# A change to a kernel

A Trainium2 kernel in raw Bass. Each change is traced through the code before it is run; then its result is given, and at the end why.

## The inputs

From the reference program:

~~~python
kernel_name = 'mk_perceiver_d1_seqx_r4_77a807'
~~~

The reference program's inputs, by name, type and shape:

~~~text
x: float32 [64, 32, 256]
ctx_768: float32 [64, 257, 192]
mask_1x1xSxS2_bk0: bool [1, 1, 32, 257]
L0_xattn_ln_gamma: float32 [256]
L0_xattn_ln_beta: float32 [256]
L0_xattn_Wq: float32 [256, 1024]
L0_xattn_Wkv: float32 [192, 2048]
L0_xattn_Wo: float32 [1024, 256]
L0_xattn_bo: float32 [256]
L0_attn_ln_gamma: float32 [256]
L0_attn_ln_beta: float32 [256]
L0_attn_W_qkv: float32 [256, 768]
L0_attn_b_qkv: float32 [768]
L0_attn_W_proj: float32 [256, 256]
L0_attn_b_proj: float32 [256]
L0_ffn_W_r: float32 [256, 256]
L0_ffn_W_k: float32 [256, 256]
L0_ffn_W_v: float32 [256, 256]
L0_ffn_mu_r: float32 [256]
L0_ffn_mu_k: float32 [256]
~~~

## The kernel

This version passes the check below. Parts that the changes do not touch are left out, as marked.

~~~python
from contextlib import ExitStack
import concourse.bass as bass
from concourse import mybir
ALU = mybir.AluOpType
ACT = mybir.ActivationFunctionType
AX = mybir.AxisListType
F32 = mybir.dt.float32
F32R = mybir.dt.float32r
I32 = mybir.dt.int32
U8 = mybir.dt.uint8
P = 128
NB, NQ, DM = 64, 32, 256
NK, DC = 257, 192
NKF = 256
NH, DH = 16, 64
SH, SD = 16, 16
GB = 8
NG = NB // GB
TOK = GB * NQ
XT_TILES = TOK // P
HT = 4
NT = NH // HT
NPAIR = NH // 2
NCTX = 4
EPS = 1e-5
BIG = 3.0e38
MASKED = 1.0e30
EXP_MAX = -87.0
RSQRT_SEED = float(0x5F3759DF)
NEWTON = 3
QK = [("main", 0), ("tail", 0), ("main", 1), ("main", 2), ("tail", 1), ("main", 3)]
N_QK = 2 * len(QK)
FIRST_USE = {0: 10, 3: 12}
PE_ORDER = (
    "S0:0 S1:0 CT:1 OT0 S2:0 S3:0 OT1 LV0 S0:1 P0:0 CT:2 LV1 WO0 XT S1:1 WO1 S2:1 S3:1 P1:0 CT:3 Q0 S0:2 AC:0 T2 S1:2 "
    "P0:1 QT S2:2 S3:2 KT P1:1 S0:3 VR S1:3 AC:1 SC0 P0:2 S2:3 S3:3 P1:2 CT:4 Q1 SC1 AC:2 S0:4 S1:4 P0:3 S2:4 PT0 Q2 CT:5 "
    "PT1 P1:3 S3:4 PV AC:3 T4 CT:6 S0:5 P0:4 PJ S1:5 S2:5 Q3 P1:4 S3:5 CT:7 S0:6 AC:4 T3 S1:6 S2:6 P0:5 S3:6 S0:7 FR P1:5 "
    "S1:7 S2:7 FK AC:5 S3:7 P0:6 FV P1:6 K0 K2 AC:6 P0:7 K4 P1:7 K6 LT K8 AC:7 CT:0 K10").split()
ACT_ORDER = (
    "CU:0 S0:0 OT0 S1:0 CT:1 S2:0 OT1 LV0 CU:1 P0:0 S3:0 CT:2 LV1 XT S0:1 U0:0 S1:1 S2:1 P1:0 U1:0 CT:3 Q0 T2 S3:1 S0:2 "
    "P0:1 QT S1:2 CU:2 U0:1 KT S2:2 P1:1 AC:0 U1:1 S3:2 P0:2 S0:3 S1:3 U0:2 CU:3 CT:4 P1:2 E0 AC:1 U1:2 Q1 S2:3 S3:3 E1 "
    "S0:4 CU:4 P0:3 AC:2 PT0 S1:4 U0:3 PT1 P1:3 U1:3 S2:4 Q2 CT:5 PV T4 CT:6 S3:4 P0:4 AC:3 S0:5 U0:4 S1:5 S2:5 P1:4 CU:5 "
    "U1:4 CT:7 S3:5 Q3 S0:6 T3 M0 CU:6 S1:6 S2:6 P0:5 AC:4 S3:6 U0:5 P1:5 U1:5 EZ S0:7 FK S1:7 S2:7 AC:5 P0:6 U0:6 S3:7 "
    "CU:7 P1:6 K0 U1:6 K1 K2 K3 P0:7 AC:6 K4 K5 U0:7 P1:7 K6 K7 U1:7 K8 K9 CT:0 K10 K11 AC:7").split()
DVE_ORDER = (
    "S0:0 A0 S1:0 A1 R0:0 CL:0 CT:1 S2:0 S3:0 A2 S0:1 CL:1 A3 A4 R1:0 WO0 S1:1 CT:2 R0:1 WO1 B0 S2:1 B1 B2 B3 B4 S3:1 "
    "CT:3 R1:1 S0:2 S1:2 AC:0 S2:2 S3:2 R0:2 KM0 KM1 VR S0:3 S1:3 R1:2 CL:2 AC:1 SC0 KM2 KM3 R0:3 S2:3 CT:4 S3:3 SM0 SC1 "
    "S0:4 R1:3 SM1 S1:4 AC:2 R0:4 CL:3 CL:4 S2:4 CT:5 S3:4 S0:5 AC:3 CT:6 R1:4 PJ S1:5 C0 S2:5 C1 R0:5 C2 C3 S3:5 C4 S0:6 "
    "CT:7 AC:4 S1:6 S2:6 R1:5 M1 S3:6 CL:5 S0:7 R0:6 FR CL:6 S1:7 R1:6 S2:7 SG AC:5 R0:7 S3:7 FV K0 CL:7 K1 R1:7 K2 K3 "
    "AC:6 K4 K5 LT K6 K7 K8 K9 CT:0 AC:7 K10 K11").split()
POOL_ORDER = (
    "CT:1 N0:0 CT:2 XB N1:0 L0:0 L1:0 N0:1 N1:1 CT:3 L0:1 N0:2 L1:1 N1:2 L0:2 X1 L1:2 CT:4 N0:3 W0 N1:3 W1 N0:4 L0:3 CT:5 "
    "L1:3 N1:4 CT:6 L0:4 L1:4 N0:5 CT:7 N1:5 N0:6 L0:5 L1:5 KA LX N1:6 L0:6 N0:7 L1:6 YO N1:7 CT:0 L0:7 L1:7").split()
PE_CLOSING = (
    "OT0 OT1 WO0 WO1 T2 KT QT SC0 VR SC1 PT0 PT1 PV T4 PJ T3 FR FK FV").split()
ACT_CLOSING = (
    "OT0 OT1 T2 KT QT E0 E1 PT0 PT1 PV T4 T3 M0 EZ FK").split()
DVE_CLOSING = (
    "WO0 WO1 B0 B1 B2 B3 B4 KM0 KM1 SC0 KM2 KM3 VR SC1 SM0 SM1 PJ C0 C1 C2 C3 C4 M1 FR SG FV").split()
POOL_CLOSING = (
    "XB X1 W0 W1 KA YO").split()
SETUP = "WK0 Q0 WK1 F0 Q1 WK2 F1 Q2 WK3 F2 Q3".split()
SETUP_TRANSPOSES = [name for name in SETUP if name[0] != "Q"]
POST_NAMES = ("OT0", "OT1", "WO0", "WO1", "T2", "QT", "KT", "VR", "SC0", "SC1", "PT0", "PT1", "PV", "T4",
              "PJ", "T3", "FR", "FK", "FV")
PRE = ("XT", "Q0", "Q1", "Q2", "Q3")
FOR_PRE = PRE + ("A0", "A1", "A2", "A3", "A4") + tuple(f"K{n}" for n in range(N_QK))
OF_BATCH = ("CU", "CL", "U0", "U1", "L0", "L1", "CT", "S0", "S1", "S2", "S3", "R0", "R1", "N0", "N1", "P0", "P1", "AC")
ONCE = ("LV0", "LV1")
OF_GROUP = ("LX", "LT")
AUX = [f"CT{name[3:]}" if name[:2] == "CT" else "LT" for name in PE_ORDER if name[:2] in ("CT", "LT")]
AUX = ["CT0"] + [name for name in AUX if name != "CT0"]
CLOSING_NEEDS = {"WO0": ("OT0", "OT1"), "QT": ("T2",), "KT": ("T2",), "VR": ("T2",), "SC0": ("QT",), "PV": ("PT0", "PT1", "VR"), "T4": ("PV",),
                 "PJ": ("T4",)}
DVE_POST = ("WO0", "WO1", "VR", "SC0", "SC1", "PJ", "FR", "FV")
LOWER_ON_DVE = ("CL",)
LN_LINKS = 5 + 3 * NEWTON
def perceiver_layer(nc, x, ctx_in, mask, g1, be1, Wq, Wkv, Wo, bo, g2, be2, Wqkv, bqkv, Wproj, bproj,
                    Wr, Wk, Wv, mur, muk, out):
    with ExitStack() as es:
        def sb(name, shape, dt=F32):
            return es.enter_context(nc.sbuf_tensor(name, shape, dt))
        def sem(name):
            return es.enter_context(nc.semaphore(name))
        def psum(name):
            return es.enter_context(nc.psum_tensor(name, [P, 512], F32))
        wq = sb("wq", [P, 2, NH * DH])
        nwk = sb("nwk", [P, NPAIR, P])
# ... lines 89 to 98 left out
        G1, B1, G2, B2, MUR, MUK, MUR1, MUK1 = range(8)
# ... lines 100 to 111 left out
        cx_in = [sb(f"cx_in{r}", [P, 2, 256]) for r in range(NCTX)]
# ... lines 113 to 116 left out
        qk_t = sb("qk_t", [P, GB, NH * NQ], F32R)
        sm = sb("sm", [P, 2, NK])
        nmx = sb("nmx", [P, 2, NT])
        ssum = sb("ssum", [P, 2, NT])
        rsum = sb("rsum", [P, 2, NT])
        pr = [sb(f"pr{r}", [P, NT, NK]) for r in range(2)]
        prT = sb("prT", [P, 2, NH * NQ])
        prT_h = sb("prT_h", [P, 2, NH * NQ], F32R)
        prT_l = sb("prT_l", [P, 2, NH * NQ], F32R)
        c_h = [sb(f"c_h{r}", [P, 2, P], F32R) for r in range(2)]
        c_l = [sb(f"c_l{r}", [P, 2, P], F32R) for r in range(2)]
        lastp = sb("lastp", [P, NT, GB])
        spread = sb("spread", [P, GB, NQ])
        lvc = sb("lvc", [P, NG, DH])
        lv = sb("lv", [P, 4, 2, DH])
        acm = sb("acm", [P, NH, TOK])
        act_ = sb("act_", [P, NPAIR, TOK])
        xn = sb("xn", [P, 2, DM])
        xnT = sb("xnT", [P, 2, TOK])
        qT = sb("qT", [P, NPAIR, TOK])
# ... lines 137 to 171 left out
        probT, ac_main, ac_tail, aux, pre, post = (psum(n) for n in ("probT", "ac_main", "ac_tail", "aux", "pre", "post"))
        qk_banks = [(score[0], score[1]), (pre, post)]
        OT_BANKS = {"OT0": (post, pre), "OT1": (aux, ac_main)}
        CLOSING_BANKS = [ac_tail, probT, score[0], score[1], post, pre, aux, ac_main]
# ... lines 176 to 179 left out
        setup_full, setup_copied, left_upper = sem("setup_full"), sem("setup_copied"), sem("left_upper")
        waits_passed = sem("waits_passed")
        x_in, xres_in, stored = sem("x_in"), sem("xres_in"), sem("stored")
        ctx_loaded = [sem(f"ctx_loaded{r}") for r in range(NCTX)]
        lv_ready, col_ready = sem("lv_ready"), sem("col_ready")
        values_full, values_copied, lvc_in = sem("values_full"), sem("values_copied"), sem("lvc_in")
        aux_full, aux_free = sem("aux_full"), sem("aux_free")
        pre_full, pre_free = sem("pre_full"), sem("pre_free")
        post_full = sem("post_full")
        post_copied = {"ScalarE": sem("post_copied_act"), "VectorE": sem("post_copied_dve")}
        qk_full, qk_upper, qk_split, ctx_upper, kM_ready = (sem(n) for n in ("qk_full", "qk_upper", "qk_split", "ctx_upper", "kM_ready"))
        scores_done, scores_masked, exp_done = sem("scores_done"), sem("scores_masked"), sem("exp_done")
        recip_done, probs_ready, lastp_ready = sem("recip_done"), sem("probs_ready"), sem("lastp_ready")
        probT_full, probT_copied = sem("probT_full"), sem("probT_copied")
        prob_upper, prob_lower = sem("prob_upper"), sem("prob_lower")
        c_upper, c_lower = sem("c_upper"), sem("c_lower")
        ac_done, acm_copied, act_copied = sem("ac_done"), sem("acm_copied"), sem("act_copied")
        ln_link = [sem(f"ln_link{n}") for n in range(3)]
        ln_ready = [sem(f"ln_ready{n}") for n in range(3)]
        xb_ready, x1b_ready, smx_ready = sem("xb_ready"), sem("x1b_ready"), sem("smx_ready")
        sexp_done, ssum_done, srecip_done, p2_ready = sem("sexp_done"), sem("ssum_done"), sem("srecip_done"), sem("p2_ready")
        half_mixed, mixed = sem("half_mixed"), sem("mixed")
        ka_ready, er_exp, er_one, r_ready = sem("ka_ready"), sem("er_exp"), sem("er_one"), sem("r_ready")
        y_ready = sem("y_ready")
        x_rows = x.rearrange("b n c -> (b n) c")
        out_rows = out.rearrange("b n c -> (b n) c")
        def token_rows(t, g):
            return t[bass.ds(g * TOK, TOK), :].rearrange("(a p) c -> p a c", p=P)
        def after(eng, s, value):
            if isinstance(value, int) and value <= 0:
                return
            eng.wait_ge(s, value)
        def alone(eng):
            eng.sem_inc(waits_passed)
        def nth(jobs, name, g):
            return g * len(jobs) + list(jobs).index(name) + 1
        def in_order(mine, g):
            order, closing = mine
            return [name for name in (closing if g == NG - 1 else order) if name in POST_NAMES]
        def post_count(mine, name, g):
            jobs = in_order(mine, g)
            return g * len(jobs) + jobs.index(name) + 1
        PE_POST = (PE_ORDER, PE_CLOSING)
        ACT_POST = tuple([name for name in order if name not in DVE_POST] for order in (ACT_ORDER, ACT_CLOSING))
        DVE_POST_JOBS = tuple([name for name in order if name in DVE_POST] for order in (DVE_ORDER, DVE_CLOSING))
        def issued(name, g):
            return post_count(PE_POST, name, g)
        def copied(name, g):
            if g < 0:
                return post_copied["ScalarE"], 0
            if name in DVE_POST:
                return post_copied["VectorE"], post_count(DVE_POST_JOBS, name, g)
            return post_copied["ScalarE"], post_count(ACT_POST, name, g)
        def post_bank(name, g):
            if g == NG - 1:
                return CLOSING_BANKS[closing_place(name) % len(CLOSING_BANKS)]
            return post
        def ot_banks(name, g):
            if g == NG - 1:
                return OT_BANKS[name]
            return post, pre
        def closing_place(name):
            return [n for n in in_order(PE_POST, NG - 1) if n not in OT_BANKS].index(name)
        def closing_before(name):
            n = closing_place(name) - len(CLOSING_BANKS)
            if n >= 0:
                return [x for x in in_order(PE_POST, NG - 1) if x not in OT_BANKS][n]
            return {-4: "OT0", -3: "OT0", -2: "OT1", -1: "OT1"}.get(n)
# ... lines 248 to 256 left out
                        own = g
                    else:
                        own = g + 1 if name in FOR_PRE else g - 1
                    if 0 <= own < NG:
                        yield name, own, int(j) if j else None
            for name in closing:
                yield name, NG - 1, None
        def context_lower(eng, g, j):
            eng.wait_ge(c_upper, g * GB + j + 1)
            eng.tensor_tensor(c_l[j % 2][:], cx_in[j % NCTX][:, :, 0:P], c_h[j % 2][:], ALU.subtract).then_inc(c_lower, 1)
        def prob_lower_part(eng, g, j, half):
            n = 2 * (g * GB + j) + half + 1
            eng.wait_ge(prob_upper, n)
            cut = slice(half * 256, (half + 1) * 256)
            eng.tensor_tensor(prT_l[:, :, cut], prT[:, :, cut], prT_h[:, :, cut], ALU.subtract).then_inc(prob_lower, 1)
        def lower_parts(eng, name, g, j, mine):
            if not mine:
                return
            if name == "CL":
                context_lower(eng, g, j)
            else:
                prob_lower_part(eng, g, j, int(name[1]))
        es.enter_context(nc.allow_non_contiguous_dma(reason="per-channel vectors, one element to a partition"))
        block = es.enter_context(nc.Block())
        N_WEIGHTS, N_STAGED_FFN, N_SMALL, N_SETUP, N_ZEROED = 8, 3, 7, 8, 4
        @block.sync
        def _(sp):
            def load_ctx(b, slot):
                rows = ctx_in[bass.ds(b, 1), 0:NKF, :].rearrange("o (k p) c -> p (o k) c", p=P)
                sp.dma_start(cx_in[slot][:, :, 0:DC], rows).then_inc(ctx_loaded[slot], 16)
                sp.dma_start(cx_in[slot][:, :, DC:256], rows[:, :, P:DC]).then_inc(ctx_loaded[slot], 16)
            def column(v):
                return v.rearrange("(k p) -> p k", p=P)
            sp.dma_start(xn[:], token_rows(x_rows, 0)).then_inc(x_in, 16)
            sp.dma_start(wq[:], Wq.rearrange("(k p) n -> p k n", p=P)).then_inc(wq_in, 16)
            sp.dma_start(wk_main, Wkv[0:P, 0:NH * DH]).then_inc(wk_staged, 16)
            sp.dma_start(wk_tail, Wkv[P:DC, 0:NH * DH]).then_inc(wk_staged, 16)
            sp.dma_start(left_in[:, 0:DC], ctx_in[:, NKF, :]).then_inc(wk_staged, 16)
            sp.dma_start(left_in[:, DC:256], ctx_in[:, NKF, P:DC]).then_inc(wk_staged, 16)
            for n, v in ((G1, g1), (B1, be1), (G2, g2), (B2, be2), (MUR, mur), (MUK, muk)):
                sp.dma_start(cols[:, n, :], column(v)).then_inc(small_in, 16)
# ... lines 298 to 314 left out
            def store(g):
                sp.wait_ge(y_ready, g + 1)
                sp.dma_start(token_rows(out_rows, g), yo[:]).then_inc(stored, 16)
            def load_residual(g):
                after(sp, y_ready, g)
                sp.dma_start(xb[:], token_rows(x_rows, g)).then_inc(xres_in, 16)
            def spread_last_values():
                sp.wait_ge(values_copied, 2)
                for h in range(NH):
                    row = ((h % 4) * 4 + h // 4) * GB
                    sp.dma_start(lvc[row:row + GB], last_values[:, h * DH:(h + 1) * DH]).then_inc(lvc_in, 16)
            def group(g, has_pre, has_post):
                if has_pre:
                    sp.wait_ge(pre_full, nth(PRE, "XT", g))
                    sp.dma_start(xn[:], token_rows(x_rows, g + 1)).then_inc(x_in, 16)
                if has_post:
# ... lines 331 to 344 left out
        def _(pool):
# ... lines 346 to 356 left out
            def columns(b, name):
                after(pool, scores_done, (b - 1) * NT)
                alone(pool)
                r = int(name[2]) % 2
                pool.tensor_copy(cT_h[r][:, :, NKF], left_h[:, :, bass.ds(b, 1)].rearrange("p k o -> p (k o)"))
                pool.tensor_copy(cT_l[r][:, :, NKF], left_l[:, :, bass.ds(b, 1)].rearrange("p k o -> p (k o)")).then_inc(col_ready, 1)
            def spread_values(g):
                if g == 0:
                    pool.wait_ge(lvc_in, 16 * NH)
                after(pool, post_full, issued("OT1", g - 1))
                alone(pool)
                own = keep[:].rearrange("p t e -> p (t e)").unsqueeze(2).broadcast_to([P, 8, DH])
                mine = lvc[:, bass.ds(g, 1), :].broadcast_to([P, 8, DH])
                pool.tensor_tensor(lv[:].rearrange("p t e d -> p (t e) d"), mine, own, ALU.mult).then_inc(lv_ready, 1)
# ... lines 371 to 383 left out
            def job(name, g):
# ... lines 385 to 402 left out
                elif name == "YO":
                    pool.wait_ge(*copied("FV", g))
                    after(pool, stored, 16 * g)
                    pool.tensor_tensor(yo[:], er, x2[:], ALU.add).then_inc(y_ready, 1)
            def run():
                for name, g, j in stream(POOL_ORDER, POOL_CLOSING):
                    if name == "CT":
                        columns(g * GB + j, f"CT{j}")
                    elif name in ("N0", "N1"):
                        normalise(g, j, int(name[1]))
                    elif name == "LX":
                        spread_values(g)
                    elif name in ("CL", "L0", "L1"):
                        lower_parts(pool, name, g, j, name not in LOWER_ON_DVE)
                    else:
                        job(name, g)
# ... lines 419 to 424 left out
        def _(pe):
            def transposes(bank, src):
                for a in range(2):
                    for k in range(2):
                        last = pe.transpose(bank[:, k * TOK + a * P:k * TOK + (a + 1) * P], src[:, a, k * P:(k + 1) * P], ident[:])
                return last
# ... lines 431 to 444 left out
            def qk_job(n, g):
# ... lines 446 to 449 left out
                if d == 0:
                    after(pe, scores_masked, g * GB * NT)
                    pe.wait_ge(pre_free, nth(PRE, "Q3", g))
                if d == 1:
                    after(pe, *copied("FV", g - 2))
                    if g == 1:
                        pe.wait_ge(values_copied, 2)
                if d >= 2:
                    pe.wait_ge(qk_split, g * N_QK + n - 2)
                kind, at = QK[d]
                if kind == "main":
                    for i in range(2):
                        for e in range(2):
                            rows, pair = slice(e * 64, e * 64 + 64), 2 * at + i
                            last = pe.matmul(banks[e][:, i * TOK:(i + 1) * TOK], nwk[rows, pair, :], qT[rows, pair, :], start=True, stop=True)
                            if i == 1:
                                last.then_inc(qk_full, 1)
                else:
                    for u in range(2):
                        for e in range(2):
                            for c in range(2):
                                rows, pair = slice(e * 64, e * 64 + 64), 4 * at + 2 * u + c
                                last = pe.matmul(banks[e][c * 64:c * 64 + 64, u * TOK:(u + 1) * TOK], nwkt[rows, pair, :], qT[rows, pair, :],
                                                 start=True, stop=True)
                            if u == 1:
                                last.then_inc(qk_full, 1)
            def aux_job(name, g):
                after(pe, aux_free, nth(AUX, name, g) - 1)
                if name[:2] == "CT":
                    j = int(name[2])
                    pe.wait_ge(ctx_loaded[j % NCTX], g * 32 * (GB // NCTX) + 32 * (j // NCTX + 1))
                    for m in range(2):
                        for k in range(2):
                            last = pe.transpose(aux[:, k * NKF + m * P:k * NKF + (m + 1) * P],
                                                cx_in[j % NCTX][:, m, k * P:(k + 1) * P], ident[:])
                else:
                    pe.wait_ge(lastp_ready, (g + 1) * GB)
                    last = pe.transpose(aux[0:NT * GB, 0:P], lastp[:].rearrange("p t b -> p (t b)"), ident[:])
                last.then_inc(aux_full, 1)
            def last_row_values(n):
                if n == 1:
                    pe.wait_ge(values_copied, 1)
                for r in range(2):
                    own = post[0:NB, :].rearrange("b (t r x) -> b t r x", r=2, x=P)[:, :, r, :]
                    main = wvn[:, n * 512:(n + 1) * 512].rearrange("p (t r x) -> p t r x", r=2, x=P)[:, :, r, :]
                    pe.matmul(own, left[:, 0, :], main, start=(r == 0), stop=False, skip_group_check=True)
                    last = pe.matmul(own, left[:, 1 + r, :], wvt[:, 2 * n:2 * n + 2, :], start=False, stop=True, skip_group_check=True)
                last.then_inc(values_full, 1)
            def scores(g, j, t):
                n = j * NT + t
                if j == 0 and t in FIRST_USE:
                    pe.wait_ge(qk_split, g * N_QK + FIRST_USE[t])
                if n >= 2:
                    pe.wait_ge(scores_masked, g * GB * NT + n - 1)
                if t == 0:
                    pe.wait_ge(aux_free, nth(AUX, f"CT{j}", g))
                    pe.wait_ge(col_ready, g * GB + j + 1)
                tile = slice(t * P, (t + 1) * P)
# ... lines 508 to 511 left out
                last.then_inc(scores_done, 1)
            def prob_transposes(g, j, half):
                n = 2 * (g * GB + j) + half
                pe.wait_ge(probs_ready, n + 1)
                after(pe, probT_copied, n)
                for m in range(2):
                    for i in range(2):
                        last = pe.transpose(probT[:, m * 256 + i * P:m * 256 + (i + 1) * P],
                                            pr[j % 2][:, 2 * half + i, m * P:(m + 1) * P], ident[:])
                last.then_inc(probT_full, 1)
            def weigh(g, j):
                n = 2 * (g * GB + j) + 2
                after(pe, acm_copied, g * GB + j)
                after(pe, act_copied, g * GB + j)
                pe.wait_ge(probT_copied, n)
                for m in range(2):
                    by_pair = prT[:, m, :].rearrange("p (n r x) -> p n r x", r=2, x=2 * NQ)
                    for r in range(2):
                        pe.matmul(ac_tail[r * 64:r * 64 + 64, 0:TOK], cx_in[j % NCTX][:, m, P:DC], by_pair[:, :, r, :],
                                  start=(m == 0), stop=(m == 1))
                pe.wait_ge(c_lower, g * GB + j + 1)
                pe.wait_ge(prob_upper, n)
                for m in range(2):
                    pe.matmul(ac_main[:], c_h[j % 2][:, m, :], prT_h[:, m, :], start=(m == 0), stop=False)
                    pe.matmul(ac_main[:], c_l[j % 2][:, m, :], prT_h[:, m, :], start=False, stop=False)
                pe.wait_ge(prob_lower, n)
                for m in range(2):
                    last = pe.matmul(ac_main[:], c_h[j % 2][:, m, :], prT_l[:, m, :], start=False, stop=(m == 1))
                last.then_inc(ac_done, 1)
            def post_job(name, g):
                if name not in POST_NAMES:
                    return
                bank = None if name in OT_BANKS else post_bank(name, g)
                order = in_order(PE_POST, g)
                n = order.index(name)
                if g == NG - 1:
                    for need in CLOSING_NEEDS.get(name, ()):
# ... lines 549 to 559 left out
                if name[:2] == "OT":
                    m = int(name[2])
                    banks = ot_banks(name, g)
                    if m == 0:
                        pe.wait_ge(acm_copied, (g + 1) * GB)
                        pe.wait_ge(act_copied, (g + 1) * GB)
                        pe.wait_ge(aux_free, (g + 1) * len(AUX))
                        pe.wait_ge(lv_ready, g + 1)
                        pe.wait_ge(values_copied, 2)
                        pe.wait_ge(qk_split, N_QK * (NG if g >= NG - 2 else g + 2))
                    quads = [(2 * m + i, slice(i * TOK, (i + 1) * TOK)) for i in range(2)]
                    for n, half in quads:
# ... lines 572 to 576 left out
                    for n, half in quads:
                        for r in range(2):
                            rows = slice(r * 64, r * 64 + 64)
                            for e in range(2):
                                pe.matmul(banks[r][e * 64:e * 64 + 64, half], wvt[rows, n, e * DH:(e + 1) * DH], act_[rows, 2 * n + e, :],
                                          start=False, stop=False, skip_group_check=True)
                    for n, half in quads:
                        for r in range(2):
                            rows = slice(r * 64, r * 64 + 64)
                            last = pe.matmul(banks[r][:, half], lv[rows, n].rearrange("p e d -> p (e d)"),
                                             spread[rows].rearrange("p b q -> p (b q)"), start=False, stop=True, skip_group_check=True)
                elif name[:2] == "WO":
                    a = int(name[2])
                    for k in range(NPAIR):
                        last = pe.matmul(bank[:, 0:DM], qT[:, k, a * P:(a + 1) * P], wo[:, k, :],
                                         start=(k == 0), stop=(k == NPAIR - 1))
                elif name == "T2":
                    pe.wait_ge(ln_ready[1], g + 1)
                    last = transposes(bank, hn)
                elif name in ("QT", "KT"):
# ... lines 597 to 713 left out
        def _(act):
            def pre_job(name, g):
                act.wait_ge(pre_full, nth(PRE, name, g))
                if name == "XT":
                    for k in range(2):
                        last = act.activation(xnT[:, k, :], pre[:, k * TOK:(k + 1) * TOK], ACT.Identity,
                                              bias=cols[:, B1, k:k + 1], scale=cols[:, G1, k:k + 1])
                else:
                    n = int(name[1])
                    last = act.activation(qT[:, 2 * n:2 * n + 2, :].rearrange("p n t -> p (n t)"), pre[:], ACT.Copy)
                last.then_inc(pre_free, 1)
            def qk_copy(n, g):
                act.wait_ge(qk_full, g * N_QK + n + 1)
                d, e = divmod(n, 2)
                kind, at = QK[d]
                bank = qk_banks[d % 2][e]
                if kind == "main":
                    dst = qk_h[:, :, 4 * at * NQ:(4 * at + 4) * NQ].rearrange("p b (i e q) -> p b i e q", e=2, q=NQ)[:, :, :, e]
                    act.activation(dst, bank[:].rearrange("p (i b q) -> p b i q", i=2, q=NQ), ACT.Copy).then_inc(qk_upper, 1)
                else:
                    for c in range(2):
# ... lines 735 to 738 left out
            def context(b, name, g):
                act.wait_ge(aux_full, nth(AUX, name, g))
                after(act, scores_done, (b - 1) * NT)
                r = int(name[2]) % 2
                act.activation(cT_h[r][:, :, 0:NKF], aux[:].rearrange("p (k m) -> p k m", k=2), ACT.Copy).then_inc(ctx_upper, 1)
            def exponent(g, j, t):
                act.wait_ge(scores_masked, g * GB * NT + j * NT + t + 1)
                if t == 0:
                    after(act, probT_full, 2 * (g * GB + j - 1))
                    after(act, lastp_ready, g * GB + j - 1)
                act.activation(pr[j % 2][:, t, :], sm[:, t % 2, :], ACT.Exp, bias=nmx[:, j % 2, t:t + 1], scale=-1.0,
                               accum_out=ssum[:, j % 2, t:t + 1]).then_inc(exp_done, 1)
            def prob_copy(g, j, half):
                act.wait_ge(probT_full, 2 * (g * GB + j) + half + 1)
                if half == 0:
                    after(act, ac_done, g * GB + j)
                act.activation(prT[:, :, half * 256:(half + 1) * 256], probT[:].rearrange("p (m c) -> p m c", m=2),
                               ACT.Copy).then_inc(probT_copied, 1)
            def prob_upper_part(g, j, half):
                act.wait_ge(probT_copied, 2 * (g * GB + j) + half + 1)
                cut = slice(half * 256, (half + 1) * 256)
                act.activation(prT_h[:, :, cut], prT[:, :, cut], ACT.Copy).then_inc(prob_upper, 1)
            def context_upper(g, j):
                act.wait_ge(aux_full, nth(AUX, f"CT{j}", g))
                after(act, ac_done, g * GB + j - 1)
                act.activation(c_h[j % 2][:], cx_in[j % NCTX][:, :, 0:P], ACT.Copy).then_inc(c_upper, 1)
            def weighed(g, j):
                act.wait_ge(ac_done, g * GB + j + 1)
                act.activation(acm[:, :, j * NQ:(j + 1) * NQ], ac_main[:].rearrange("p (h q) -> p h q", q=NQ),
                               ACT.Copy).then_inc(acm_copied, 1)
            def post_job(name, g):
                if name not in ("OT0", "OT1", "T2", "QT", "KT", "E0", "E1", "PT0", "PT1", "PV", "T4", "T3", "M0", "FK", "EZ"):
                    return
                if name in ("E0", "E1"):
                    a = int(name[1])
                    act.wait_ge(*copied(f"SC{a}", g))
                    act.activation(sc[:, a], sc[:, a], ACT.Exp, scale=float(SD) ** -0.5).then_inc(sexp_done, 1)
                    return
                if name == "M0":
                    act.wait_ge(*copied("T3", g))
                    for n, mu1 in enumerate((MUR1, MUK1)):
                        for k in range(2):
                            last = act.activation(mixt[:, 2 * n + k, :].rearrange("p (b q) -> p b q", q=NQ), x3T[:, k, :, 0:NQ],
                                                  ACT.Copy, scale=cols[:, mu1, k:k + 1])
                        last.then_inc(half_mixed, 1)
                    return
                if name == "EZ":
                    act.wait_ge(*copied("FR", g))
                    act.activation(er, er, ACT.Exp, scale=-1.0).then_inc(er_exp, 1)
                    return
                bank = None if name in OT_BANKS else post_bank(name, g)
                act.wait_ge(post_full, issued(name, g))
                if name[:2] == "OT":
                    m = int(name[2])
                    for r in range(2):
                        dst = qT[:, 4 * m:4 * m + 4, :].rearrange("p (n r) t -> p n r t", r=2)[:, :, r, :]
                        last = act.activation(dst, ot_banks(name, g)[r][:].rearrange("p (n t) -> p n t", n=2), ACT.Copy)
                elif name == "T2":
                    for k in range(2):
                        last = act.activation(hT[:, k, :], bank[:, k * TOK:(k + 1) * TOK], ACT.Identity,
                                              bias=cols[:, B2, k:k + 1], scale=cols[:, G2, k:k + 1])
                elif name == "QT":
                    for k in range(2):
                        last = act.activation(q2T[:, k, :], bank[:, k * TOK:(k + 1) * TOK], ACT.Identity, bias=bcol[:, k:k + 1])
                elif name == "KT":
                    for k in range(2):
                        last = act.activation(kT2[:, k, :], bank[:, k * TOK:(k + 1) * TOK], ACT.Identity, bias=bcol[:, 2 + k:3 + k])
                elif name[:2] == "PT":
                    last = act.activation(p2T[:, int(name[2])].rearrange("p c q -> p (c q)"), bank[:], ACT.Copy)
                elif name == "PV":
                    last = act.activation(cv[:].rearrange("p a c -> p (a c)"), bank[:], ACT.Copy)
                elif name == "T4":
                    for k in range(2):
                        last = act.activation(cvT[:, k, :], bank[:, k * TOK:(k + 1) * TOK], ACT.Identity, bias=bcol[:, 4 + k:5 + k])
                elif name == "T3":
                    last = act.activation(x3T[:, :, :, 1:NQ + 1], bank[:].rearrange("p (k b q) -> p k b q", k=2, q=NQ), ACT.Copy)
                elif name == "FK":
                    after(act, ka_ready, g)
                    last = act.activation(kr.rearrange("p k t -> p (k t)"), bank[:], ACT.Relu)
                last.then_inc(post_copied["ScalarE"], 1)
# ... lines 819 to 864 left out
        def _(dve):
            def layer_norm(n, stage, g, src, dst, scale, shift):
                def linked(i):
                    dve.wait_ge(ln_link[n], g * LN_LINKS + i)
                w, y, q = lw[:, n, 0, :], lw[:, n, 1, :], lw[:, n, 2, :]
                if stage == 0:
                    dve.bn_stats(st[:, n, 0, :], src[:, 0, :])
                    dve.bn_stats(st[:, n, 1, :], src[:, 1, :]).then_inc(ln_link[n], 1)
                    linked(1)
                    alone(dve)
                    dve.bn_aggr(mv[:, n, 0, :], st[:, n, 0, :])
                    dve.bn_aggr(mv[:, n, 1, :], st[:, n, 1, :]).then_inc(ln_link[n], 1)
                elif stage < 4:
                    if stage == 1:
                        linked(2)
                        dve.tensor_scalar(w, mv[:, n, :, 1], scale, shift, ALU.mult, ALU.add).then_inc(ln_link[n], 1)
                        linked(3)
                        dve.tensor_scalar(li[:, n, :], w.bitcast(I32), 1, None, ALU.logical_shift_right).then_inc(ln_link[n], 1)
                        linked(4)
                        dve.tensor_scalar(y.bitcast(I32), li[:, n, :], -1.0, RSQRT_SEED, ALU.mult, ALU.add).then_inc(ln_link[n], 1)
                    i = 5 + 3 * (stage - 1)
                    linked(i)
# ... lines 887 to 889 left out
                    linked(i + 2)
                    dve.scalar_tensor_tensor(out=y, in0=q, scalar=1.5, in1=y, op0=ALU.add, op1=ALU.mult).then_inc(ln_link[n], 1)
                else:
                    linked(LN_LINKS)
# ... lines 894 to 897 left out
            def norm_input(stage, g):
                if stage == 0:
                    dve.wait_ge(x_in, 16 * (g + 1))
                layer_norm(0, stage, g, xn, xn, 1.0 + EPS, EPS * EPS)
            def qk_lower(n, g):
                dve.wait_ge(qk_upper, g * N_QK + n + 1)
                d, e = divmod(n, 2)
                kind, at = QK[d]
                bank = qk_banks[d % 2][e]
                if kind == "main":
                    upper, dst = (t[:, :, 4 * at * NQ:(4 * at + 4) * NQ].rearrange("p b (i e q) -> p b i e q", e=2, q=NQ)[:, :, :, e] for t in (qk_h, qk_l))
                    dve.tensor_tensor(dst, bank[:].rearrange("p (i b q) -> p b i q", i=2, q=NQ), upper, ALU.subtract).then_inc(qk_split, 1)
                else:
                    heads = qk_t[:, :, 8 * at * NQ:(8 * at + 8) * NQ].rearrange("p b (u x q) -> p b u x q", u=2, q=NQ)
                    for c in range(2):
                        own, other = slice(c * 64, c * 64 + 64), slice(64 - c * 64, 128 - c * 64)
                        last = dve.tensor_tensor(heads[other, :, :, 2 * c + e], bank[own].rearrange("p (u b q) -> p b u q", u=2, q=NQ),
                                                 heads[own, :, :, 2 * c + e], ALU.subtract)
                    last.then_inc(qk_split, 1)
            def ctx_lower(b, name, g):
                dve.wait_ge(ctx_upper, b + 1)
                r = int(name[2]) % 2
                dve.tensor_tensor(cT_l[r][:, :, 0:NKF], aux[:].rearrange("p (k m) -> p k m", k=2),
                                  cT_h[r][:, :, 0:NKF], ALU.subtract).then_inc(aux_free, 1)
            def mask_scores(g, j, t):
                n = g * GB * NT + j * NT + t
                dve.wait_ge(scores_done, n + 1)
                after(dve, exp_done, n - 1)
                alone(dve)
                dve.tensor_tensor_reduce(sm[:, t % 2, :], score[t % 2][:, 0:NK], mbias[:], DH ** -0.5, BIG,
                                         ALU.add, ALU.min, nmx[:, j % 2, t:t + 1]).then_inc(scores_masked, 1)
            def reciprocals(g, j, half):
                dve.wait_ge(exp_done, g * GB * NT + j * NT + 2 * half + 2)
                s = slice(2 * half, 2 * half + 2)
                dve.reciprocal(rsum[:, j % 2, s], ssum[:, j % 2, s]).then_inc(recip_done, 1)
            def prob_copy(g, j, half):
                dve.wait_ge(probT_full, 2 * (g * GB + j) + half + 1)
                if half == 0:
                    after(dve, ac_done, g * GB + j)
                dve.tensor_copy(prT[:, :, half * 256:(half + 1) * 256], probT[:].rearrange("p (m c) -> p m c", m=2)).then_inc(probT_copied, 1)
            def weighed(g, j):
                dve.wait_ge(ac_done, g * GB + j + 1)
                dve.tensor_copy(act_[:, :, j * NQ:(j + 1) * NQ],
                                ac_tail[:, 0:TOK].rearrange("p (n q) -> p n q", q=NQ)).then_inc(act_copied, 1)
            def aux_job(name, g):
                if name == "LT":
                    dve.wait_ge(aux_full, nth(AUX, name, g))
                    for r in range(4):
                        own = aux[0:NQ, r * NQ:(r + 1) * NQ].unsqueeze(1).broadcast_to([NQ, GB, NQ])
                        last = dve.tensor_tensor(spread[r * NQ:(r + 1) * NQ], own,
                                                 seqm[:].unsqueeze(2).broadcast_to([NQ, GB, NQ]), ALU.mult)
                    last.then_inc(aux_free, 1)
            def post_job(name, g):
                bank = post_bank(name, g) if name in POST_NAMES and name not in OT_BANKS else None
                if name in ("WO0", "WO1"):
# ... lines 953 to 955 left out
                    after(dve, y_ready, g)
                    dve.tensor_tensor(x1[:, a, :], bank[:, 0:DM], xb[:, a, :], ALU.add).then_inc(post_copied["VectorE"], 1)
                elif name[0] == "B":
                    if name == "B0":
                        dve.wait_ge(*copied("WO1", g))
                    layer_norm(1, int(name[1]), g, x1, hn, 1.0 + EPS, EPS * EPS)
                elif name[:2] == "KM":
                    a, c = divmod(int(name[2]), 2)
                    if name == "KM0":
                        dve.wait_ge(*copied("KT", g))
                    if name == "KM2":
                        dve.wait_ge(post_full, issued("SC0", g))
                    dve.tensor_tensor(kM[:, c], kT2[:, c, a * P:(a + 1) * P].unsqueeze(1).broadcast_to([P, 8, P]),
                                      headm[:].unsqueeze(2).broadcast_to([P, 8, P]), ALU.mult).then_inc(kM_ready, 1)
                elif name[:2] == "SC":
                    a = int(name[2])
                    dve.wait_ge(post_full, issued(name, g))
                    rows = bank[:].rearrange("p (h k) -> p h k", k=NQ)
                    dve.tensor_reduce(smx[:, a, :], rows, AX.X, ALU.max).then_inc(smx_ready, 1)
                    dve.wait_ge(smx_ready, 2 * g + a + 1)
                    dve.tensor_tensor(sc[:, a], rows, smx[:, a, :].unsqueeze(2).broadcast_to([P, SH, NQ]),
                                      ALU.subtract).then_inc(post_copied["VectorE"], 1)
                elif name[:2] == "SM":
                    a = int(name[2])
                    dve.wait_ge(sexp_done, 2 * g + a + 1)
                    dve.tensor_reduce(ssm[:, a, :], sc[:, a], AX.X, ALU.add).then_inc(ssum_done, 1)
                    dve.wait_ge(ssum_done, 4 * g + 2 * a + 1)
                    dve.tensor_scalar(ssm[:, a, :], ssm[:, a, :], 1e-12, None, ALU.max).then_inc(ssum_done, 1)
# ... lines 984 to 992 left out
                elif name == "PJ":
                    dve.wait_ge(post_full, issued(name, g))
                    dve.wait_ge(x1b_ready, g + 1)
                    dve.tensor_tensor(x2[:].rearrange("p a c -> p (a c)"), bank[:], xb[:].rearrange("p a c -> p (a c)"),
                                      ALU.add).then_inc(post_copied["VectorE"], 1)
                elif name[0] == "C":
                    if name == "C0":
                        dve.wait_ge(*copied("PJ", g))
                    layer_norm(2, int(name[1]), g, x2, hn, 1.0, EPS)
                elif name == "M1":
# ... lines 1003 to 1076 left out
_INS = ["x", "ctx_768", "mask_1x1xSxS2_bk0", "L0_xattn_ln_gamma", "L0_xattn_ln_beta", "L0_xattn_Wq", "L0_xattn_Wkv",
        "L0_xattn_Wo", "L0_xattn_bo", "L0_attn_ln_gamma", "L0_attn_ln_beta", "L0_attn_W_qkv", "L0_attn_b_qkv",
        "L0_attn_W_proj", "L0_attn_b_proj", "L0_ffn_W_r", "L0_ffn_W_k", "L0_ffn_W_v", "L0_ffn_mu_r", "L0_ffn_mu_k"]
_OUTS = [((NB, NQ, DM), "float32")]
def kernel(**inputs):
# ... lines 1082 to 1087 left out
    for name in _INS:
        a = _np.ascontiguousarray(inputs[name])
        arrays[f"in_{name}_dram"] = a
        args.append(nc.dram_tensor(f"in_{name}_dram", a.shape, _mybir.dt.from_np(a.dtype), kind="ExternalInput").ap())
    for i, (shape, dtype) in enumerate(_OUTS):
        dt = _mybir.dt.from_np(_np.dtype(dtype))
        args.append(nc.dram_tensor(f"out_{i}_dram", shape, dt, kind="ExternalOutput").ap())
# ... lines 1095 to 1098 left out
~~~

## The check

Each version is built for the chip and then run in the instruction-level simulator with its race detector on. The run must end, and the outputs must be finite and agree with the reference within bounds. A version can fail by a data race, a semaphore race, a deadlock, NaN or inf, wrong values, a read of memory that it has not written, or a refusal by the build. The simulator fills memory that was never written with NaN and refuses most reads of bytes that still belong to an earlier tile.

## Change 1, to the kernel above

~~~diff
--- before.py
+++ after.py
@@ -32,25 +32,25 @@
 N_QK = 2 * len(QK)
 FIRST_USE = {0: 10, 3: 12}
 PE_ORDER = (
-    "S0:0 S1:0 CT:1 OT0 S2:0 S3:0 OT1 LV0 S0:1 P0:0 CT:2 LV1 WO0 XT S1:1 WO1 S2:1 S3:1 P1:0 CT:3 Q0 S0:2 AC:0 T2 S1:2 "
-    "P0:1 QT S2:2 S3:2 KT P1:1 S0:3 VR S1:3 AC:1 SC0 P0:2 S2:3 S3:3 P1:2 CT:4 Q1 SC1 AC:2 S0:4 S1:4 P0:3 S2:4 PT0 Q2 CT:5 "
-    "PT1 P1:3 S3:4 PV AC:3 T4 CT:6 S0:5 P0:4 PJ S1:5 S2:5 Q3 P1:4 S3:5 CT:7 S0:6 AC:4 T3 S1:6 S2:6 P0:5 S3:6 S0:7 FR P1:5 "
-    "S1:7 S2:7 FK AC:5 S3:7 P0:6 FV P1:6 K0 K2 AC:6 P0:7 K4 P1:7 K6 LT K8 AC:7 CT:0 K10").split()
+    "OT0 CT:1 S0:0 S1:0 OT1 LV0 S2:0 S3:0 LV1 CT:2 S0:1 WO0 P0:0 S1:1 WO1 P1:0 S2:1 S3:1 AC:0 S0:2 P0:1 T2 S1:2 XT "
+    "S2:2 P1:1 QT S3:2 CT:3 Q0 KT AC:1 S0:3 VR CT:4 P0:2 S1:3 SC0 P1:2 S2:3 S3:3 Q1 AC:2 SC1 P0:3 S0:4 Q2 PT0 S1:4 "
+    "P1:3 S2:4 PT1 Q3 S3:4 CT:5 PV AC:3 P0:4 T4 S0:5 S1:5 CT:6 PJ P1:4 S2:5 S3:5 AC:4 CT:7 T3 S0:6 S1:6 P0:5 S2:6 FR "
+    "S3:6 P1:5 FK AC:5 P0:6 S0:7 S1:7 P1:6 S2:7 S3:7 FV AC:6 K0 K2 P0:7 K4 P1:7 LT K6 AC:7 K8 CT:0 K10").split()
 ACT_ORDER = (
-    "CU:0 S0:0 OT0 S1:0 CT:1 S2:0 OT1 LV0 CU:1 P0:0 S3:0 CT:2 LV1 XT S0:1 U0:0 S1:1 S2:1 P1:0 U1:0 CT:3 Q0 T2 S3:1 S0:2 "
-    "P0:1 QT S1:2 CU:2 U0:1 KT S2:2 P1:1 AC:0 U1:1 S3:2 P0:2 S0:3 S1:3 U0:2 CU:3 CT:4 P1:2 E0 AC:1 U1:2 Q1 S2:3 S3:3 E1 "
-    "S0:4 CU:4 P0:3 AC:2 PT0 S1:4 U0:3 PT1 P1:3 U1:3 S2:4 Q2 CT:5 PV T4 CT:6 S3:4 P0:4 AC:3 S0:5 U0:4 S1:5 S2:5 P1:4 CU:5 "
-    "U1:4 CT:7 S3:5 Q3 S0:6 T3 M0 CU:6 S1:6 S2:6 P0:5 AC:4 S3:6 U0:5 P1:5 U1:5 EZ S0:7 FK S1:7 S2:7 AC:5 P0:6 U0:6 S3:7 "
-    "CU:7 P1:6 K0 U1:6 K1 K2 K3 P0:7 AC:6 K4 K5 U0:7 P1:7 K6 K7 U1:7 K8 K9 CT:0 K10 K11 AC:7").split()
+    "CU:0 OT0 CT:1 S0:0 S1:0 OT1 LV0 S2:0 S3:0 LV1 CT:2 S0:1 P0:0 CU:1 U0:0 S1:1 P1:0 U1:0 S2:1 S3:1 AC:0 CU:2 S0:2 "
+    "P0:1 T2 S1:2 XT U0:1 S2:2 P1:1 QT U1:1 S3:2 CT:3 Q0 KT AC:1 S0:3 CT:4 P0:2 U0:2 S1:3 P1:2 S2:3 U1:2 E0 S3:3 Q1 "
+    "CU:3 AC:2 CU:4 E1 P0:3 S0:4 Q2 PT0 S1:4 U0:3 P1:3 S2:4 PT1 U1:3 Q3 S3:4 CT:5 PV AC:3 P0:4 CU:5 U0:4 T4 S0:5 S1:5 "
+    "CT:6 P1:4 U1:4 S2:5 S3:5 AC:4 CT:7 T3 M0 S0:6 S1:6 P0:5 U0:5 CU:6 S2:6 EZ S3:6 P1:5 U1:5 FK AC:5 CU:7 P0:6 S0:7 "
+    "U0:6 S1:7 P1:6 U1:6 S2:7 S3:7 AC:6 K0 K1 K2 P0:7 K3 U0:7 K4 P1:7 U1:7 K5 K6 AC:7 K7 K8 K9 CT:0 K10 K11").split()
 DVE_ORDER = (
-    "S0:0 A0 S1:0 A1 R0:0 CL:0 CT:1 S2:0 S3:0 A2 S0:1 CL:1 A3 A4 R1:0 WO0 S1:1 CT:2 R0:1 WO1 B0 S2:1 B1 B2 B3 B4 S3:1 "
-    "CT:3 R1:1 S0:2 S1:2 AC:0 S2:2 S3:2 R0:2 KM0 KM1 VR S0:3 S1:3 R1:2 CL:2 AC:1 SC0 KM2 KM3 R0:3 S2:3 CT:4 S3:3 SM0 SC1 "
-    "S0:4 R1:3 SM1 S1:4 AC:2 R0:4 CL:3 CL:4 S2:4 CT:5 S3:4 S0:5 AC:3 CT:6 R1:4 PJ S1:5 C0 S2:5 C1 R0:5 C2 C3 S3:5 C4 S0:6 "
-    "CT:7 AC:4 S1:6 S2:6 R1:5 M1 S3:6 CL:5 S0:7 R0:6 FR CL:6 S1:7 R1:6 S2:7 SG AC:5 R0:7 S3:7 FV K0 CL:7 K1 R1:7 K2 K3 "
-    "AC:6 K4 K5 LT K6 K7 K8 K9 CT:0 AC:7 K10 K11").split()
+    "CT:1 S0:0 CL:0 A0 S1:0 A1 S2:0 S3:0 A2 R0:0 A3 R1:0 CT:2 S0:1 WO0 A4 S1:1 WO1 CL:1 R0:1 B0 S2:1 S3:1 B1 B2 B3 "
+    "AC:0 B4 R1:1 S0:2 S1:2 S2:2 S3:2 CT:3 R0:2 AC:1 CL:2 KM0 S0:3 R1:2 KM1 VR CT:4 S1:3 SC0 S2:3 KM2 R0:3 KM3 S3:3 "
+    "SM0 CL:3 AC:2 SC1 R1:3 S0:4 SM1 S1:4 CL:4 S2:4 R0:4 S3:4 CT:5 AC:3 R1:4 S0:5 S1:5 CT:6 R0:5 PJ C0 S2:5 C1 CL:5 C2 "
+    "S3:5 C3 AC:4 C4 CT:7 R1:5 S0:6 M1 S1:6 R0:6 S2:6 FR S3:6 SG CL:6 AC:5 R1:6 S0:7 S1:7 R0:7 CL:7 S2:7 S3:7 FV AC:6 "
+    "K0 K1 R1:7 K2 K3 K4 LT K5 K6 AC:7 K7 K8 K9 CT:0 K10 K11").split()
 POOL_ORDER = (
-    "CT:1 N0:0 CT:2 XB N1:0 L0:0 L1:0 N0:1 N1:1 CT:3 L0:1 N0:2 L1:1 N1:2 L0:2 X1 L1:2 CT:4 N0:3 W0 N1:3 W1 N0:4 L0:3 CT:5 "
-    "L1:3 N1:4 CT:6 L0:4 L1:4 N0:5 CT:7 N1:5 N0:6 L0:5 L1:5 KA LX N1:6 L0:6 N0:7 L1:6 YO N1:7 CT:0 L0:7 L1:7").split()
+    "XB CT:1 N0:0 CT:2 N1:0 L0:0 L1:0 N0:1 N1:1 X1 L0:1 CT:3 L1:1 N0:2 N1:2 CT:4 L0:2 L1:2 N0:3 W0 N1:3 W1 L0:3 N0:4 "
+    "CT:5 L1:3 N1:4 L0:4 CT:6 L1:4 N0:5 CT:7 N1:5 N0:6 LX L0:5 L1:5 KA N1:6 L0:6 N0:7 L1:6 YO N1:7 L0:7 L1:7 CT:0").split()
 PE_CLOSING = (
     "OT0 OT1 WO0 WO1 T2 KT QT SC0 VR SC1 PT0 PT1 PV T4 PJ T3 FR FK FV").split()
 ACT_CLOSING = (
@@ -123,8 +123,9 @@
         prT = sb("prT", [P, 2, NH * NQ])
         prT_h = sb("prT_h", [P, 2, NH * NQ], F32R)
         prT_l = sb("prT_l", [P, 2, NH * NQ], F32R)
-        c_h = [sb(f"c_h{r}", [P, 2, P], F32R) for r in range(2)]
-        c_l = [sb(f"c_l{r}", [P, 2, P], F32R) for r in range(2)]
+        c_hl = [sb(f"c_hl{r}", [P, 2, 2 * DC], F32R) for r in range(2)]
+        UPPER, TAILS, LOWER = slice(0, P), slice(P, 2 * DC - P), slice(2 * DC - P, 2 * DC)
+        act_low = sb("act_low", [64, NH * NQ])
         lastp = sb("lastp", [P, NT, GB])
         spread = sb("spread", [P, GB, NQ])
         lvc = sb("lvc", [P, NG, DH])
@@ -192,7 +193,7 @@
         recip_done, probs_ready, lastp_ready = sem("recip_done"), sem("probs_ready"), sem("lastp_ready")
         probT_full, probT_copied = sem("probT_full"), sem("probT_copied")
         prob_upper, prob_lower = sem("prob_upper"), sem("prob_lower")
-        c_upper, c_lower = sem("c_upper"), sem("c_lower")
+        c_upper, c_lower, tail_lower = sem("c_upper"), sem("c_lower"), sem("tail_lower")
         ac_done, acm_copied, act_copied = sem("ac_done"), sem("acm_copied"), sem("act_copied")
         ln_link = [sem(f"ln_link{n}") for n in range(3)]
         ln_ready = [sem(f"ln_ready{n}") for n in range(3)]
@@ -263,7 +264,9 @@
                 yield name, NG - 1, None
         def context_lower(eng, g, j):
             eng.wait_ge(c_upper, g * GB + j + 1)
-            eng.tensor_tensor(c_l[j % 2][:], cx_in[j % NCTX][:, :, 0:P], c_h[j % 2][:], ALU.subtract).then_inc(c_lower, 1)
+            c, src = c_hl[j % 2], cx_in[j % NCTX]
+            eng.tensor_tensor(c[:, :, DC:2 * P], src[:, :, P:DC], c[:, :, P:DC], ALU.subtract)
+            eng.tensor_tensor(c[:, :, LOWER], src[:, :, 0:P], c[:, :, UPPER], ALU.subtract).then_inc(c_lower, 1)
         def prob_lower_part(eng, g, j, half):
             n = 2 * (g * GB + j) + half + 1
             eng.wait_ge(prob_upper, n)
@@ -523,20 +526,17 @@
                 n = 2 * (g * GB + j) + 2
                 after(pe, acm_copied, g * GB + j)
                 after(pe, act_copied, g * GB + j)
-                pe.wait_ge(probT_copied, n)
-                for m in range(2):
-                    by_pair = prT[:, m, :].rearrange("p (n r x) -> p n r x", r=2, x=2 * NQ)
-                    for r in range(2):
-                        pe.matmul(ac_tail[r * 64:r * 64 + 64, 0:TOK], cx_in[j % NCTX][:, m, P:DC], by_pair[:, :, r, :],
-                                  start=(m == 0), stop=(m == 1))
                 pe.wait_ge(c_lower, g * GB + j + 1)
                 pe.wait_ge(prob_upper, n)
+                c = c_hl[j % 2]
                 for m in range(2):
-                    pe.matmul(ac_main[:], c_h[j % 2][:, m, :], prT_h[:, m, :], start=(m == 0), stop=False)
-                    pe.matmul(ac_main[:], c_l[j % 2][:, m, :], prT_h[:, m, :], start=False, stop=False)
+                    pe.matmul(ac_main[:], c[:, m, UPPER], prT_h[:, m, :], start=(m == 0), stop=False)
+                    pe.matmul(ac_main[:], c[:, m, LOWER], prT_h[:, m, :], start=False, stop=False)
+                    pe.matmul(ac_tail[:], c[:, m, TAILS], prT_h[:, m, :], start=(m == 0), stop=False)
                 pe.wait_ge(prob_lower, n)
                 for m in range(2):
-                    last = pe.matmul(ac_main[:], c_h[j % 2][:, m, :], prT_l[:, m, :], start=False, stop=(m == 1))
+                    pe.matmul(ac_main[:], c[:, m, UPPER], prT_l[:, m, :], start=False, stop=(m == 1))
+                    last = pe.matmul(ac_tail[:], c[:, m, TAILS], prT_l[:, m, :], start=False, stop=(m == 1))
                 last.then_inc(ac_done, 1)
             def post_job(name, g):
                 if name not in POST_NAMES:
@@ -750,20 +750,23 @@
                                accum_out=ssum[:, j % 2, t:t + 1]).then_inc(exp_done, 1)
             def prob_copy(g, j, half):
                 act.wait_ge(probT_full, 2 * (g * GB + j) + half + 1)
-                if half == 0:
-                    after(act, ac_done, g * GB + j)
+                after(act, prob_lower, 2 * (g * GB + j - 1) + half + 1)
                 act.activation(prT[:, :, half * 256:(half + 1) * 256], probT[:].rearrange("p (m c) -> p m c", m=2),
                                ACT.Copy).then_inc(probT_copied, 1)
             def prob_upper_part(g, j, half):
                 act.wait_ge(probT_copied, 2 * (g * GB + j) + half + 1)
+                if half == 0:
+                    after(act, ac_done, g * GB + j)
                 cut = slice(half * 256, (half + 1) * 256)
                 act.activation(prT_h[:, :, cut], prT[:, :, cut], ACT.Copy).then_inc(prob_upper, 1)
             def context_upper(g, j):
                 act.wait_ge(aux_full, nth(AUX, f"CT{j}", g))
                 after(act, ac_done, g * GB + j - 1)
-                act.activation(c_h[j % 2][:], cx_in[j % NCTX][:, :, 0:P], ACT.Copy).then_inc(c_upper, 1)
+                act.activation(c_hl[j % 2][:, :, 0:DC], cx_in[j % NCTX][:, :, 0:DC], ACT.Copy).then_inc(c_upper, 1)
             def weighed(g, j):
                 act.wait_ge(ac_done, g * GB + j + 1)
+                after(act, act_copied, g * GB + j)
+                act.activation(act_low[:], ac_tail[64:128], ACT.Copy).then_inc(tail_lower, 1)
                 act.activation(acm[:, :, j * NQ:(j + 1) * NQ], ac_main[:].rearrange("p (h q) -> p h q", q=NQ),
                                ACT.Copy).then_inc(acm_copied, 1)
             def post_job(name, g):
@@ -930,15 +933,13 @@
                 dve.wait_ge(exp_done, g * GB * NT + j * NT + 2 * half + 2)
                 s = slice(2 * half, 2 * half + 2)
                 dve.reciprocal(rsum[:, j % 2, s], ssum[:, j % 2, s]).then_inc(recip_done, 1)
-            def prob_copy(g, j, half):
-                dve.wait_ge(probT_full, 2 * (g * GB + j) + half + 1)
-                if half == 0:
-                    after(dve, ac_done, g * GB + j)
-                dve.tensor_copy(prT[:, :, half * 256:(half + 1) * 256], probT[:].rearrange("p (m c) -> p m c", m=2)).then_inc(probT_copied, 1)
             def weighed(g, j):
-                dve.wait_ge(ac_done, g * GB + j + 1)
-                dve.tensor_copy(act_[:, :, j * NQ:(j + 1) * NQ],
-                                ac_tail[:, 0:TOK].rearrange("p (n q) -> p n q", q=NQ)).then_inc(act_copied, 1)
+                dve.wait_ge(tail_lower, g * GB + j + 1)
+                upper, lower = (t.rearrange("p (n r e q) -> p n r e q", r=2, e=2, q=NQ) for t in (ac_tail[0:64], act_low[:]))
+                for r in range(2):
+                    own = act_[r * 64:r * 64 + 64, :, j * NQ:(j + 1) * NQ].rearrange("p (n e) q -> p n e q", e=2)
+                    last = dve.tensor_tensor(own, upper[:, :, r], lower[:, :, r], ALU.add)
+                last.then_inc(act_copied, 1)
             def aux_job(name, g):
                 if name == "LT":
                     dve.wait_ge(aux_full, nth(AUX, name, g))
~~~

### Trace

1. The hunks in order.
- Orders: all four engine job orders are rewritten. On PE, OT0 now comes first, and `OT1 LV0` now precede `S2:0 S3:0`.
- SBUF: `c_h`/`c_l` give way to `c_hl` ([128,2,384] F32R, two slots), and `act_low` [64,512] is new.
- Semaphore: `tail_lower` is added.
- `context_lower`: two subtractions into `c_hl`.
- `weigh`: `ac_tail` is now written by full 128x512 F32R matmuls, no longer from `prT` and `cx_in`.
- ACT `prob_copy` waits on `prob_lower`, `prob_upper_part` waits on `ac_done`, `context_upper` copies 192 columns, and `weighed` also copies `ac_tail[64:128]`.
- DVE: `prob_copy` is removed and `weighed` becomes an add.

2. Slices. UPPER is 0:128, TAILS is slice(128, 256), LOWER is 256:384. `context_upper` writes 0:192. `context_lower` writes `DC:2 * P` = 192:256 from `src[:, :, P:DC]` minus `c[:, :, P:DC]`, both 64 wide, and then 256:384. Every column that PE reads is written. Only the second subtraction increments `c_lower`. The Trainium skill, on TensorE and queue depths, states that the VectorE queue is strict FIFO, and neither subtraction reads the other's output. Both SBUF inputs start at partition 0, so no quadrant mismatch arises. Closed by `pe.wait_ge(c_lower, g * GB + j + 1)`.

3. Do the values of the tail still agree? Stationary TAILS gives output rows 0:64 = upper tail times probabilities and rows 64:128 = lower tail times probabilities. Each sums m=0,1 with `prT_h` and then `prT_l`. Start is set at m=0 only, one group per bank over all 512 columns, which is exactly one 2 KiB bank. The add of the two halves restores the product. The old mapping was columns (n r x), x=64, into `act_[r*64.., 2n+e, q]`. The new one takes `[:, :, r]` of (n r e q), shape [64,4,2,32], and writes `(n e) q` of 8x32. The mapping is identical.

4. `act_low` and the `ac_tail` bank. ACT AC:0 waits ac_done 1, with no effective wait on `act_copied`. It writes `act_low` and raises tail_lower to 1. DVE waits 1, adds, and raises act_copied to 1. ACT AC:1 waits act_copied 1, and AC:7 waits 7. PE AC:j waits acm_copied and act_copied of j, so both readers of `ac_tail` have ended before it writes. ACT's `ac_tail` read is complete before DVE's begins, and ACT's next read is of `ac_main`, another bank. The DVE add takes one PSUM input and one SBUF input, which is legal. Closed.

5. `prT` reuse. PE no longer reads it. P0:1 waits prob_lower 1 and P1:1 waits 2. P0:0 of group 1 waits 2*7+1 = 15, the lower part of batch 7, half 0. `prob_lower_part` itself waited on `prob_upper`, so both readers are done. `prT_h`: U0:1 waits ac_done 1, and U1:1 follows U0:1 in ACT order. `prT_l`: L0:1 waits prob_upper 3, which comes after that same wait. Closed.

6. `c_hl` reuse: CU:2 waits ac_done 1 and writes slot 0, last read by AC:0. CU:0 of group 1 waits ac_done 7, which is batch 6. `cx_in` reload waits are in lines left out. PE AC:j still waits for `c_lower`, so ac_done still covers the readers of `cx_in`.

7. Deadlock by order? PE AC:0 needs CU:0, CL:0, U0:0, U1:0, L0:0, L1:0. All precede AC:0 on ACT, and none on DVE or Pool waits for it. CU:2 follows AC:0 on ACT. In the middle, ACT AC:3 needs DVE AC:2, which sits well before it. At the end, PE is `K4 P1:7 LT K6 AC:7 K8`, DVE is `K4 LT K5 K6 AC:7 K7`, and ACT is `K5 K6 AC:7 K7`. K6 on PE waits qk_split 4 and K8 waits 6; neither depends on AC:7. No cycle appears in the printed lines.

8. Bank hand-over at the group start, since OT and LV jobs moved. `qk_banks = [(score[0], score[1]), (pre, post)]`; K10 on PE has d=5, so it writes `pre` and `post`. ACT K11 reads `post` through `qk_copy`, and DVE K11 reads it again (`bank = qk_banks[d % 2][e]`, e=1) and brings qk_split to 12. For g>=1, OT0 carries `pe.wait_ge(qk_split, N_QK * (...))`, so `post` is free. Closed for later groups.

9. Group 0 is different. OT0 and OT1 have own = -1 and are not yielded. PE then runs CT:1, S0:0, S1:0, LV0. LV0 is `last_row_values(0)`, which writes `post[0:NB, :]` with start at r=0. Its only wait sits under `if n == 1`. Which earlier PE wait covers DVE K11?
- CT:1: aux_free >= nth(AUX,"CT1",0)-1 = 1, met by DVE CT:0, which stands before K10 and K11. It also waits ctx_loaded of slot 1, a load.
- S0:0: `FIRST_USE[0]` = qk_split 10, aux_free 1, col_ready 1 (Pool).
- S1:0: t=1 is not in FIRST_USE, and n=1 is below 2, so there is no wait.
None reaches 12. S3:0 waits qk_split 12 (`FIRST_USE = {0: 10, 3: 12}`), and S2:0 waits on scores_masked 1, which follows K11 on DVE. Before the change both stood ahead of LV0; now both stand behind it.

10. Could the queue order help? PE order does not order DVE. K10's matmuls being complete says nothing of their readers. The Trainium skill on PSUM says that TensorE writing a bank and quadrant while VectorE or ScalarE reads it is a collision, and partitions 0:64 are common to both. If LV0 wins, K11 also splits overwritten values of `post` for rows 0:64. The PE dispatcher `run` is left out, so a wait around the LV call cannot be excluded, but nothing printed supplies one.

11. XT writes `pre` after S3:0, so that bank is covered. LV1 follows S3:0 and waits values_copied 1. `c_hl` and `act_low` add 4 KiB per partition net; the full total cannot be formed.

12. Weighing: the new tail arithmetic and its semaphores close. The remaining fault is LV0 in group 0 writing `post` unordered with the K11 reads by ACT and DVE. It is a missing order on every schedule, so the race detector should name it before values are compared. The forecast is a data race on a PSUM bank, the remaining doubt being the unseen dispatcher.

Verdict before the run: it fails with a data race (chance of passing: 27 in 100).

### Result

The version failed with a data race.

~~~text
PsumBankConflict: PSUM bank conflict (core 0): PE WRITE(post) and the earlier DVE READ(post) both use PSUM bank 7, partitions 0-31, and nothing orders them: the earlier instruction is DVE instruction #53 and engine PE is only synchronized with DVE instructions through #51.
Prior Instruction I-10777 : DVE TensorTensor wait:S[qk_upper]>=12 out=[dt.float32r@qk_l_set+416:[[4096, 128], [512, 8], [64, 2], [1, 32]]] in=[dt.float32@post_set:[[512, 128], [32, 8], [256, 2], [1, 32]], dt.float32r@qk_h_set+416:[[4096, 128], [512, 8], [64, 2], [1, 32]]] op=AluOpType.subtract  update:S[qk_split]++1
Current Instruction I-1838 :  PE Matmult out=[dt.float32@post_set:[[512, 64], [256, 2], [1, 128]]] in=[dt.float32@wvn_set:[[1024, 128], [256, 2], [1, 128]], dt.float32@kM_set+1024:[[2048, 128], [1, 64]]] start_tensor_calc=True stop_tensor_calc=False tile_size=(128, 64) tile_position=(0, 0) 
~~~

## Trying a fix

Step 9 already found this fault. The message's DVE read is K11, waiting `qk_upper` 12, of `post` in bank 7; the PE write is `last_row_values(0)`. PE knows DVE through #51, short of #53. PE needs `qk_split` 12 before LV0; waiting inside LV0 keeps the new orders.

~~~diff
--- before.py
+++ after.py
@@ -491,4 +491,6 @@
                 last.then_inc(aux_full, 1)
             def last_row_values(n):
+                if n == 0:
+                    pe.wait_ge(qk_split, N_QK)
                 if n == 1:
                     pe.wait_ge(values_copied, 1)
~~~

DVE's K11 raises `qk_split` to 12 only after ACT's K11, so both readers of `post` end before LV0. All twelve increments need only jobs on PE that precede LV0, K0 to K10 among them, so no cycle arises. Later `qk_split` increments are DVE's and follow the counted ones. LV1 comes behind S3:0's wait. The remaining risk is a second fault hidden by the first, in moved jobs whose bodies are left out, or in the values of the new tail. Chance of passing: 85 in 100.

The patched version passed the check.

The pass confirms the cause: with `pe.wait_ge(qk_split, N_QK)` ahead of LV0, the race is gone, and the new orders and the new tail arithmetic stand; the patched version was not run on a chip. The patch cures the fault. It gives up the overlap of LV0 with K10 and K11. Only K11's reads of `post` were in the race; K10 reads `pre`, and the wait covers it because it stands ahead of K11. Moving LV0 behind `S3:0` in `PE_ORDER` is another place, untested.

## Why change 1 failed

The rule comes from the message and the Trainium skill's PSUM page: two engines may not use one bank and quadrant unordered. The page describes `PSUM_COLLISION` with wrong reads and adds that the chip does not arbitrate, so a chip whose timing overlaps would be harmed; an early LV0 write would also corrupt K11's input. Before the change, S3:0 stood ahead of LV0 and its `FIRST_USE[3]` wait of 12 protected `post`.

The trace in hindsight. The forecast was right, by the real cause. Step 9 decided it: it listed each PE wait ahead of LV0 in group 0 and found none above `qk_split` 10, while S3:0 with 12 had moved behind. Step 8 supplied the readers of `post`.

The failing run settles the doubt of step 10: the unseen dispatcher supplies no wait. The `cx_in` reload in step 6 rested on left-out lines. The patched version keeps the tail arithmetic and passes, which agrees with steps 2 to 5.

To carry over. When a job order is rewritten, list for each moved job the waits it inherited from earlier jobs on its engine, especially in the first group where some jobs are not issued. Then check that the remaining waits, on whichever semaphore, order the job behind the last use by every other engine of the PSUM bank or buffer that it writes.
